# A change to a kernel

A Trainium2 kernel in raw Bass. Each change is traced through the code before it is run; then its result is given, and at the end why.

## The inputs

From the reference program:

~~~python
kernel_name = 'mk_perceiver_d1_seqx_r4_2d76fa'
~~~

The reference program's inputs, by name, type and shape:

~~~text
x: float32 [64, 32, 256]
ctx_1024: float32 [64, 257, 256]
L0_xattn_w_q: float32 [256, 1024]
L0_xattn_w_k: float32 [256, 1024]
L0_xattn_w_v: float32 [256, 1024]
L0_xattn_w_o: float32 [1024, 256]
L0_attn_Wq: float32 [256, 256]
L0_attn_Wk: float32 [256, 256]
L0_attn_Wv: float32 [256, 256]
L0_attn_Wo: float32 [256, 256]
L0_attn_bo: float32 [256]
L0_ffn_w_gate: float32 [704, 256]
L0_ffn_w_up: float32 [704, 256]
L0_ffn_w_down: float32 [256, 704]
~~~

## The kernel

This version passes the check below. Parts that the changes do not touch are left out, as marked.

~~~python
from contextlib import ExitStack
import concourse.bass as bass
from concourse import mybir
P = 128
ALU = mybir.AluOpType
ACT = mybir.ActivationFunctionType
F32 = mybir.dt.float32
U32 = mybir.dt.uint32
BF16 = mybir.dt.bfloat16
AX_X = mybir.AxisListType.X
LN_EPS = 1e-5
MASK_ADD = -10000.0
# ... lines 13 to 20 left out
class Chain:
    def __init__(self, eng, sem, per_tile):
        self.eng, self.sem, self.per_tile = eng, sem, per_tile
    def begin(self, tile):
        self.base, self.n = tile * self.per_tile, 0
    def __call__(self, ins):
        self.n += 1
        assert self.n <= self.per_tile
        ins.then_inc(self.sem, 1)
        self.eng.wait_ge(self.sem, self.base + self.n)
    def later(self, ins):
        self.n += 1
        ins.then_inc(self.sem, 1)
    def sync(self):
        self.eng.wait_ge(self.sem, self.base + self.n)
    def end(self):
        assert self.n == self.per_tile, (self.n, self.per_tile)
def perceiver_layer(nc, x, ctx_1024, xw_q, xw_k, xw_v, xw_o, sw_q, sw_k, sw_v, sw_o, sb_o,
                    w_gate, w_up, w_down, out):
    B, SQ, D = x.shape
    SK = ctx_1024.shape[1]
    XI = xw_q.shape[1]
    F = w_gate.shape[0]
    H = 16
    XD, SD = XI // H, D // H
    N = B * SQ
    T = N // P
    BT = P // SQ
    KD = D // P
    XP = XI // P
    FC = -(-F // P)
    FR = F - (FC - 1) * P
    NB, FB = D // QBLK, F // QBLK
# ... lines 54 to 56 left out
    HT = P // SD
    with ExitStack() as ctx:
        def sb(name, shape, dt=F32):
            return ctx.enter_context(nc.sbuf_tensor(name, shape, dt))
# ... lines 61 to 70 stand in the diff
        ident = sb("ident", [P, P])
        xwq = sb("xwq", [P, KD, XI])
        xwk = sb("xwk", [P, KD, XI])
        xwv = sb("xwv", [P, KD, XI])
        xwo = sb("xwo", [P, XP, D])
        swq, swk, swv, swo = (sb(n, [P, KD, D]) for n in ("swq", "swk", "swv", "swo"))
        bo_rows = sb("bo_rows", [P, D])
        wgT = sb("wgT", [P, KD, F])
        wuT = sb("wuT", [P, KD, F])
        wdT = sb("wdT", [P, FC, D])
        neg_half = sb("neg_half", [P, T])
        key_mask = sb("key_mask", [P, SK])
# ... lines 83 to 88 stand in the diff
        NS = T - 1 - W0
        WB = -(-NBLK // NS)
        WS = WB * QBLK
        w_raw = sb("w_raw", [P, NS * WS])
        w_cur, w_pow, w_xn = sb("w_cur", [P, WS]), sb("w_pow", [P, WS]), sb("w_xn", [P, WS])
        w_amax, w_scale, w_inv = sb("w_amax", [P, WB]), sb("w_scale", [P, WB]), sb("w_inv", [P, WB])
        s_dw, s_wq = sem("weight_steps"), sem("weight_slice_quantised")
        needs_all_keys = sb("needs_all_keys", [P, 1], mybir.dt.int32)
        n_stats, n_mv, n_ve, n_rstd = sb("n_stats", [P, T, 6]), sb("n_mv", [P, T, 2]), sb("n_ve", [P, T]), \
            sb("n_rstd", [P, T])
        n_shift = sb("n_shift", [P, T])
        a_v = sb("a_v", [P, H, SD + 1])
        f_hqT = sb("f_hqT", [P, FC, P])
        s_load, s_known = sem("later_weights_loaded"), sem("needs_all_keys_known")
        s_clear = sem("pads_cleared")
# ... lines 104 to 111 left out
        for at, dst in ((w_gate_at, wgT), (w_up_at, wuT)):
# ... lines 113 to 124 left out
        def statistics(part, step):
# ... lines 126 to 129 left out
            nc.vector.tensor_scalar(n_ve[:, t0:t1], n_mv[:, t0:t1, 1], LN_EPS, None, ALU.add).then_inc(s_n_ve, 1)
# ... lines 131 to 151 left out
        def cross_attention():
            with ExitStack() as st1:
                def psb(name, shape, dt=F32):
                    return st1.enter_context(nc.sbuf_tensor("x_" + name, shape, dt))
# ... lines 156 to 191 left out
                s_s, s_sh, s_e, s_p = sem("scores"), sem("shifted"), sem("exp_ready"), sem("probsT_ready")
# ... lines 193 to 199 left out
                s_fin = sem("bound_steps")
# ... lines 201 to 203 left out
                def sp_program(sp):
# ... lines 205 to 210 left out
                    def load_weight(dst, w, done):
                        sp.dma_start(dst[:], w.rearrange("(c p) n -> p c n", p=P)).then_inc(done, 16)
# ... lines 213 to 224 left out
                    for at, w in ((w_gate_at, w_gate), (w_up_at, w_up)):
                        dst = w_raw[:, at:at + FC * D].rearrange("p (c d) -> p c d", c=FC)
                        sp.dma_start(dst[:, 0:FC - 1, :],
                                     w[0:(FC - 1) * P, :].rearrange("(c p) d -> p c d", p=P)).then_inc(s_w, 16)
                        sp.dma_start(dst[0:FR, FC - 1, :], w[(FC - 1) * P:F, :]).then_inc(s_w, 16)
                    sp.dma_start(w_raw[:, w_down_at:w_down_at + KD * F].rearrange("p (c f) -> p c f", c=KD),
                                 w_down.rearrange("(c p) f -> p c f", p=P)).then_inc(s_w, 16)
                    for dst, w in ((swq, sw_q), (swk, sw_k), (swv, sw_v), (swo, sw_o)):
                        sp.dma_start(dst[:], w.rearrange("(c p) n -> p c n", p=P)).then_inc(s_load, 16)
# ... lines 234 to 238 left out
                def pool_program(pool):
                    def masks():
# ... lines 241 to 243 left out
                        for g in range(HG):
                            rows = slice(g * SQ, (g + 1) * SQ)
# ... lines 246 to 250 left out
                        pool.sem_inc(s_const_ready, 1)
                    def blanks():
# ... lines 253 to 260 left out
                        nc.gpsimd.memset(wdT[:, FC - 1, :], 0.0).then_inc(s_clear, 1)
                        nc.gpsimd.memset(a_v[:], 1.0).then_inc(s_clear, 1)
                        nc.gpsimd.memset(f_hqT[:], 0.0).then_inc(s_clear, 1)
                        nc.gpsimd.memset(key_copies[:], 0.0)
                        step(nc.gpsimd.memset(causal_rows[:], 0.0))
                        step(nc.gpsimd.affine_select(out=causal_rows[0:SQ], in_=causal_rows[0:SQ],
                                                     compare_op=ALU.is_ge, fill=NEG_HUGE, base=0,
                                                     pattern=[[0, BT], [1, SQ]], channel_multiplier=-1))
                        step(nc.gpsimd.affine_select(out=key_copies[:], in_=key_copies[:],
                                                     compare_op=ALU.not_equal, fill=1.0, base=0,
                                                     pattern=[[0, H], [1, SQ]], channel_multiplier=-1))
                        step(nc.gpsimd.affine_select(out=head_rows[:], in_=head_rows[:], compare_op=ALU.is_ge,
# ... lines 273 to 278 stand in the diff
                    nc.gpsimd.affine_select(out=ident[:], in_=ident[:], compare_op=ALU.not_equal, fill=1.0,
                                            base=0, pattern=[[-1, P]], channel_multiplier=1)
                    step(nc.gpsimd.memset(neg_half[:], -0.5))
                    for part, (t0, t1) in enumerate(PARTS):
# ... lines 283 to 291 left out
                def pe_program(pe):
# ... lines 293 to 318 left out
                    def scores(t):
                        pe.wait_ge(s_qc, t + 1)
                        pe.wait_ge(s_kc, t + 1)
                        pe.wait_ge(s_kca, t + 1)
                        for j in range(XP):
                            for b in range(BT):
                                last = nc.tensor.matmul(bank[0][b * SQ:(b + 1) * SQ, j * 2 * SQ:(j + 1) * 2 * SQ],
                                                        qT[:, j, b * SQ:(b + 1) * SQ],
                                                        kb[:, j, b].rearrange("p h k -> p (h k)"),
                                                        start=True, stop=True, tile_position=(0, b * SQ))
                        last.then_inc(s_s, 1)
                    def project_v(t, last_o):
                        if last_o is not None:
                            pe.wait_ge(s_oc, last_o)
                        for half in range(2):
                            for k in range(KD):
                                last = nc.tensor.matmul(bank45[:, half, :], xcT[:, KD + k, :],
                                                        xwv[:, k, half * 512:(half + 1) * 512],
                                                        start=(k == 0), stop=(k == KD - 1))
                        last.then_inc(s_v, 1)
                    def weigh(t, spread):
# ... lines 340 to 344 left out
                        for h in range(H):
                            j, half = h // 2, (h % 2) * XD
                            for b in range(BT):
                                rows = slice(b * SQ, (b + 1) * SQ)
# ... lines 349 to 352 left out
                    def output(t):
                        pe.wait_ge(s_oc, t + 1)
                        for j in range(XP):
                            last = nc.tensor.matmul(bank67[:, 0, 0:D], oT[:, j].rearrange("p b q -> p (b q)"),
                                                    xwo[:, j, :], start=(j == 0), stop=(j == XP - 1))
                        last.then_inc(s_y, 1)
# ... lines 359 to 409 left out
                def act_program(act):
                    def turned(src):
                        return src.rearrange("p (k n) -> p k n", n=P)
                    def copy_xc(t):
                        act.wait_ge(s_t, t + 1)
                        nc.scalar.copy(xcT[:], turned(bank[1][:])).then_inc(s_tc, 1)
                    def copy_q(t):
                        act.wait_ge(s_q, t + 1)
                        act.wait_ge(s_qu, t + 1)
                        nc.scalar.copy(qT[:].rearrange("p (a j) n -> p a (j n)", a=2), bank67[:]).then_inc(s_qc, 1)
# ... lines 420 to 422 left out
                    def copy_v(t):
                        act.wait_ge(s_v, t + 1)
                        nc.scalar.copy(v[:].rearrange("p (a n) -> p a n", a=2), bank45[:]).then_inc(s_vc, 1)
# ... lines 426 to 433 left out
                    def spread_k(t):
                        act.wait_ge(s_k, t + 1)
                        for i in range(2):
                            rows = slice(i * XD, (i + 1) * XD)
# ... lines 438 to 440 left out
                    act.wait_ge(s_c[0], 16 * BT)
# ... lines 442 to 446 left out
                    act.wait_ge(s_c[1], 16 * BT)
# ... lines 448 to 459 left out
                    act.wait_ge(s_c[2], 16 * BT)
# ... lines 461 to 474 left out
                    act.wait_ge(s_clear, 3)
                    for n, (parts, rows, width, dst) in enumerate(groups):
                        act.wait_ge(s_wt, n + 1)
                        nc.scalar.copy(dst, wt_bank[n % len(wt_bank)][0:rows, 0:width]).then_inc(s_wtc, 1)
                def dve_program(dve):
                    def tile_of(buf, t):
                        return buf[:, bass.ds(t, 1), :].rearrange("p o d -> p (o d)")
                    def normalise(t):
                        nc.vector.tensor_scalar(xn[:], tile_of(xall, t), mv[:, bass.ds(t, 1), 0:1].rearrange(
                            "p o e -> p (o e)"), rstd[:, bass.ds(t, 1)], ALU.subtract, ALU.mult).then_inc(s_xn, 1)
                    def spread_k(t):
                        dve.wait_ge(s_k, t + 1)
                        for i in range(2):
                            rows = slice(i * XD, (i + 1) * XD)
# ... lines 489 to 491 left out
                    def softmax_shift(t):
# ... lines 493 to 498 left out
                        nc.vector.tensor_tensor(pr[:], pr[:], pm[:].unsqueeze(2).to_broadcast([P, H, SQ]),
                                                ALU.subtract).then_inc(s_sh, 1)
# ... lines 501 to 522 left out
                    def add_residual(t):
                        dve.wait_ge(s_y, t + 1)
                        nc.vector.tensor_tensor(tile_of(xall, t), bank67[:, 0, 0:D], tile_of(xall, t),
                                                ALU.add).then_inc(s_x1, 1)
# ... lines 527 to 530 left out
                    def row_statistics(part):
# ... lines 532 to 540 left out
                        dve.sem_inc(s_ve, 1)
# ... lines 542 to 565 left out
                    dve.sem_inc(s_x1, 1)
                    dve.sem_inc(s_qu, 1)
# ... lines 568 to 582 left out
                    nc.vector.tensor_copy(reach[:], bank[1][:, 0:XP]).then_inc(s_colc, 1)
# ... lines 584 to 597 left out
                    step.begin(T - 1)
                    softmax_shift(T - 1)
                    softmax_divide(T - 1)
                    turn_probs()
# ... lines 602 to 611 stand in the diff
                    n_step.begin(0)
                    dve.wait_ge(s_n_st, T - 1)
                    statistics(0, n_step)
                    add_residual(T - 1)
                    dve.wait_ge(s_hb, 1)
                    fin(nc.vector.tensor_reduce(tops[0:XP, 1:2], bank[0][0:XP, 0:2], AX_X, ALU.max))
                    dve.sem_inc(s_tops, 1)
# ... lines 619 to 629 left out
                    dve.sem_inc(s_known, 1)
# ... lines 631 to 634 left out
        def all_keys():
            with ExitStack() as st1:
                def psb(name, shape, dt=F32):
                    return st1.enter_context(nc.sbuf_tensor("g_" + name, shape, dt))
# ... lines 639 to 658 left out
                sc = psb("scores", [P, 2, SK])
# ... lines 660 to 693 left out
                def sp_program(sp):
                    with failed(sp):
                        sp.dma_start(xall[:], x_dram).then_inc(s_xl, 16)
                        sp.sem_inc(s_yd, 16)
# ... lines 698 to 715 left out
                def pe_program(pe):
                    with failed(pe):
# ... lines 718 to 726 left out
                        pe.sem_inc(s_ct, 1)
                        with pe.Fori(0, B) as b:
# ... lines 729 to 761 left out
                            def scores(g):
                                for r in range(HG):
                                    h = g * HG + r
                                    last = nc.tensor.matmul(bank[1 + g % 2][r * SQ:(r + 1) * SQ, 0:SK], qz[:, h, :],
                                                            kT[:, h // 2, :], start=True, stop=True,
                                                            tile_position=(0, r * SQ))
                                last.then_inc(s_s, 1)
# ... lines 769 to 795 left out
                def act_program(act):
                    with failed(act):
# ... lines 798 to 802 left out
                        act.sem_inc(s_kvc, 1)
                        act.sem_inc(s_yc, 1)
                        with act.Fori(0, B) as b:
                            act.wait_ge(s_ct, b + 2)
                            nc.scalar.copy(ctxT[:], keys[:, :, 0:SK]).then_inc(s_cc, 1)
                            for n in range(NKV):
                                act.wait_ge(s_kv, b * NKV + n + 1)
                                if n < XP:
                                    nc.scalar.copy(kT[:, n, :], bank45[:, n % 2, 0:SK]).then_inc(s_kvc, 1)
                                else:
                                    c, half = divmod(n - XP, 2)
                                    m = crows(c)
                                    nc.scalar.copy(v[0:m, c, half * VH:(half + 1) * VH],
                                                   bank45[0:m, n % 2, 0:VH]).then_inc(s_kvc, 1)
# ... lines 817 to 831 left out
                            nc.scalar.copy(y[:], bank67[0:SQ, 1, 0:D]).then_inc(s_yc, 1)
                        act.wait_ge(s_n_shift, 3)
                def dve_program(dve):
                    with failed(dve):
# ... lines 836 to 844 left out
                        nc.vector.tensor_scalar(ve[:], mv[:, :, 1], LN_EPS, None, ALU.add).then_inc(s_ve, 1)
                        dve.wait_ge(s_rstd, 1)
                        for t in range(T):
                            if t >= 2:
                                dve.wait_ge(s_xt, t - 1)
                            nc.vector.tensor_scalar(xn[:, t % 2, :], xall[:, t, :], mv[:, t, 0:1], rstd[:, t:t + 1],
                                                    ALU.subtract, ALU.mult).then_inc(s_xn, 1)
# ... lines 852 to 855 left out
                        with dve.Fori(0, B) as b:
                            step.begin(b)
                            dve.wait_ge(s_q, b + 1)
                            for half in range(2):
                                rows = slice(half * XD, (half + 1) * XD)
                                nc.vector.tensor_copy(
                                    qz[rows, :, :].rearrange("p (j o) q -> p o j q", o=2)[:, half],
                                    bank[0][rows, 0:XP * SQ].rearrange("p (j q) -> p j q", j=XP)).then_inc(s_qc, 1)
                            for g in range(G):
# ... lines 865 to 874 left out
                                dve.sem_inc(s_p, 1)
                            step.end()
                        dve.wait_ge(s_yl, 16)
                        nc.vector.tensor_tensor(xall[:].rearrange("p t d -> p (t d)"),
                                                xall[:].rearrange("p t d -> p (t d)"),
                                                xnT[:].rearrange("p k n -> p (k n)"), ALU.add).then_inc(s_x1, 1)
# ... lines 881 to 885 left out
                        n_step = Chain(dve, s_n, 1)
# ... lines 887 to 890 left out
        def rest():
            with ExitStack() as st2:
                def psb(name, shape, dt=F32):
                    return st2.enter_context(nc.sbuf_tensor(name, shape, dt))
# ... lines 895 to 901 stand in the diff
                a_inv = psb("a_inv", [P, H])
                a_o = psb("a_o", [P, D])
                a_oT = psb("a_oT", [P, KD, P])
                a_res = psb("a_res", [P, D])
                f_stats, f_mv, f_ve, f_rstd = psb("f_stats", [P, 6]), psb("f_mv", [P, 2]), psb("f_ve", [P, 1]), \
                    psb("f_rstd", [P, 1])
                f_xn = psb("f_xn", [P, D])
                f_grid_x = psb("f_grid_x", [P, D])
                f_amax_x, f_scale_x, f_inv_x = psb("f_amax_x", [P, NB]), psb("f_scale_x", [P, NB]), psb("f_inv_x", [P, NB])
                f_grid = psb("f_grid", [P, F])
                f_amax, f_scale, f_inv = psb("f_amax", [P, FB]), psb("f_scale", [P, FB]), psb("f_inv", [P, FB])
                f_xq = psb("f_xq", [P, D])
                f_xqT = psb("f_xqT", [P, KD, P])
                f_th = psb("f_tanh", [P, F])
# ... lines 916 to 923 left out
                s_a_qk, s_a_qc, s_a_kb = sem("a_qk_projected"), sem("a_qT_ready"), sem("a_kblocks_ready")
                s_a_v, s_a_vc = sem("a_v_projected"), sem("a_v_ready")
                s_a_s, s_a_sh, s_a_e = sem("a_scores"), sem("a_shifted"), sem("a_exp_ready")
                s_a_st, s_a_begun = sem("a_exp_turned"), sem("a_values_begun")
                s_a_o, s_a_oc = sem("a_out"), sem("a_out_ready")
# ... lines 929 to 935 left out
                s_f_xq, s_f_xt, s_f_xc = sem("f_xq_ready"), sem("f_xq_turned"), sem("f_xqT_ready")
                s_f_g, s_f_u, s_f_th, s_f_h = sem("f_gate"), sem("f_up"), sem("f_tanh_ready"), sem("f_hidden_ready")
                s_f_hq, s_f_ht, s_f_hc = sem("f_hq_ready"), sem("f_hq_turned"), sem("f_hqT_ready")
                s_f_d, s_f_out, s_stored = sem("f_down"), sem("f_out_ready"), sem("out_stored")
                A_STEPS, X_STEPS, F_STEPS = 2, 1 + 2 + 1 + 3 + 2, 2 + 3 + 2
                def steps(eng, step):
                    for t in range(-1, 3):
                        step(t, True, t >= 0, t >= 1, t >= 2, False)
                    with eng.Fori(3, T - 1) as t:
# ... lines 945 to 952 stand in the diff
                        sp.wait_ge(s_f_out, t + 2)
                        sp.dma_start(out_dram[:, bass.ds(t, 1), :].rearrange("p o d -> p (o d)"),
                                     f_out[:]).then_inc(s_stored, 16)
                    sp.wait_ge(s_stored, 16 * T + 16)
                def pool_program(pool):
                    def root(ve, rstd, ready, done, t):
                        pool.wait_ge(ready, t + 1)
                        nc.gpsimd.tensor_tensor(rstd[:], ve[:], neg_half[:, 0:1], ALU.pow).then_inc(done, 1)
                    def rescale_x(t):
                        pool.wait_ge(s_f_xr, t + 1)
                        if not (isinstance(t, int) and t == 0):
                            pool.wait_ge(s_f_xt, t)
                        nc.gpsimd.tensor_tensor(f_xq[:].rearrange("p (n e) -> p n e", e=QBLK),
                                                f_xn[:].rearrange("p (n e) -> p n e", e=QBLK),
                                                f_scale_x[:].unsqueeze(2).to_broadcast([P, NB, QBLK]),
                                                ALU.mult).then_inc(s_f_xq, 1)
                    def residual(t):
                        pool.wait_ge(s_x2, t + 1)
                        nc.gpsimd.tensor_tensor(a_res[:], xall[:, bass.ds(t, 1), :].rearrange("p o d -> p (o d)"),
                                                bo_rows[:], ALU.add).then_inc(s_a_res, 1)
                    def step(t, project, attend, norm, gate, down):
                        if norm:
                            root(f_ve, f_rstd, s_f_ve, s_f_rstd, t - 1)
                        if attend:
                            residual(t)
                        if norm:
                            rescale_x(t - 1)
# ... lines 980 to 996 stand in the diff
                            pe.wait_ge(s_a_sh, shifted)
                        if turned is not None:
                            pe.wait_ge(s_n_xc, turned)
                        pe.wait_ge(s_f_hq, t + 1)
                        for c in range(FC):
                            m = P if c < FC - 1 else FR
                            last = nc.tensor.transpose(h_bank[c // 4][0:m, (c % 4) * P:(c % 4 + 1) * P],
                                                       f_hq[:, c * P:c * P + m], ident[:])
                        last.then_inc(s_f_ht, 1)
                    def turn_xn(t):
                        pe.wait_ge(s_n_xn, t + 1)
                        for k in range(KD):
                            last = nc.tensor.transpose(bank[0][:, k * P:(k + 1) * P], n_xn[:, k * P:(k + 1) * P],
                                                       ident[:])
                        last.then_inc(s_n_xt, 1)
                    def down_product(t, gated):
                        pe.wait_ge(s_f_hc, t + 1)
                        pe.wait_ge(s_f_out, t + 1)
                        if gated is not None:
                            pe.wait_ge(s_f_h, gated)
                        for c in range(FC):
# ... lines 1018 to 1040 stand in the diff
                                                            w[:, k, c0:c1], start=(k == 0), stop=(k == KD - 1))
                            last.then_inc(done, 1)
                    def values(t):
                        pe.wait_ge(s_x2, t + 1)
# ... lines 1045 to 1069 stand in the diff
                        pe.wait_ge(s_a_oc, t + 1)
                        for k in range(KD):
# ... lines 1072 to 1094 stand in the diff
                            project_qk(t + 1)
                        if attend:
                            values(t)
# ... lines 1098 to 1104 stand in the diff
                    steps(pe, step)
                def act_program(act):
                    def turned(src, n):
                        return src.rearrange("p (k n) -> p k n", n=P)[:, 0:n, :]
                    def copy_h(t):
                        act.wait_ge(s_f_ht, t + 1)
                        nc.scalar.copy(f_hqT[0:FR, FC - 1, :], h_bank[1][0:FR, (FC - 5) * P:(FC - 4) * P])
                        if FC > 5:
                            nc.scalar.copy(f_hqT[:, 4:FC - 1, :], turned(h_bank[1], FC - 5))
                        nc.scalar.copy(f_hqT[:, 0:4, :], turned(h_bank[0][:, :], 4)).then_inc(s_f_hc, 1)
                    def normalise_n(t):
# ... lines 1116 to 1120 left out
                        nc.scalar.activation(n_xn[:], xall[:, bass.ds(t, 1), :].rearrange("p o d -> p (o d)"),
                                             ACT.Identity, bias=n_shift[:, bass.ds(t, 1)],
                                             scale=n_rstd[:, bass.ds(t, 1)]).then_inc(s_n_xn, 1)
                    def copy_xn(t):
                        act.wait_ge(s_n_xt, t + 1)
                        nc.scalar.copy(n_xnT[:], turned(bank[0][:, :], KD)).then_inc(s_n_xc, 1)
                    def exp(t):
                        act.wait_ge(s_a_sh, t + 1)
# ... lines 1129 to 1153 stand in the diff
                        nc.scalar.copy(a_oT[:], turned(bank[0][:, :], KD)).then_inc(s_a_otc, 1)
                    def step(t, project, attend, norm, gate, down):
                        if project:
                            normalise_n(t + 1)
                        if gate:
                            copy_xq(t - 2)
                        if gate and not attend:
# ... lines 1161 to 1163 left out
                        if attend:
# ... lines 1165 to 1180 left out
                def dve_program(dve):
                    dve.sem_inc(s_x2, 1)
                    dve.sem_inc(s_f_out, 1)
                    a_step = Chain(dve, s_a, A_STEPS)
                    x_step = Chain(dve, s_fx, X_STEPS)
                    f_step = Chain(dve, s_f, F_STEPS)
# ... lines 1187 to 1190 left out
                    def add_out(t):
                        dve.wait_ge(s_f_d, t + 1)
                        dve.wait_ge(s_stored, 16 * t + 16)
                        nc.vector.tensor_tensor(f_out[:], down_bank, tile_of(t), ALU.add).then_inc(s_f_out, 1)
                    def step(t, project, attend, norm, gate, down):
# ... lines 1196 to 1203 stand in the diff
                            dve.wait_ge(s_a_res, t)
# ... lines 1205 to 1212 stand in the diff
                            x_step(nc.vector.bn_stats(f_stats[:], tile_of(t - 1)))
                            dve.sem_inc(s_f_st, 1)
                            x_step(nc.vector.bn_aggr(f_mv[:], f_stats[:]))
                            nc.vector.tensor_scalar(f_ve[:], f_mv[:, 1:2], LN_EPS, None, ALU.add).then_inc(s_f_ve, 1)
                        if attend:
                            dve.wait_ge(s_a_e, t + 1)
                            nc.vector.transpose(a_sT[:], a_s[:]).then_inc(s_a_st, 1)
                        if norm:
                            if gate:
                                dve.wait_ge(s_f_xq, t - 1)
                            dve.wait_ge(s_f_rstd, t)
                            x_step(nc.vector.tensor_scalar(f_xn[:], tile_of(t - 1), f_mv[:, 0:1], f_rstd[:],
                                                           ALU.subtract, ALU.mult))
                            xv = blocks(f_xn[:])
                            block_scales(nc, x_step, xv, f_amax_x[:], f_scale_x[:], f_inv_x[:])
                            in_units(nc, xv, f_inv_x[:], NB, xv, s_f_xs)
                        if gate:
                            f_step.begin(t - 2)
# ... lines 1231 to 1237 stand in the diff
                        if gate:
                            f_step.sync()
                            dve.wait_ge(s_f_u, t - 1)
                            f_step.later(nc.vector.scalar_tensor_tensor(
                                out=f_h[:], in0=f_h[:], scalar=0.5,
                                in1=bank67[:].rearrange("p a n -> p (a n)")[:, 0:F], op0=ALU.mult, op1=ALU.mult))
                        if norm:
                            from_grid(nc, x_step, f_xn[:], f_grid_x[:])
                        if gate:
                            f_step.sync()
                            dve.sem_inc(s_f_h, 1)
                            f_step.later(nc.vector.tensor_reduce(f_amax[:], blocks(f_h[:]), AX_X, ALU.max,
                                                                 apply_absolute_value=True))
                        if norm:
                            x_step.sync()
                            dve.sem_inc(s_f_xr, 1)
# ... lines 1254 to 1259 left out
                        if attend:
# ... lines 1261 to 1263 left out
                            nc.vector.tensor_tensor(a_o[:].rearrange("p (h d) -> p h d", h=H), heads[:, :, 0:SD],
                                                    a_inv[:].unsqueeze(2).to_broadcast([P, H, SD]),
                                                    ALU.mult).then_inc(s_a_oc, 1)
# ... lines 1267 to 1304 left out
    step(nc.vector.tensor_reduce(amax, w, AX_X, ALU.max, apply_absolute_value=True))
# ... lines 1306 to 1318 left out
    step.later(nc.vector.scalar_tensor_tensor(out=xn, in0=xn, scalar=BELOW_ONE, in1=p2, op0=ALU.mult, op1=ALU.add))
# ... lines 1320 to 1322 left out
def in_units(nc, w, inv, nb, out, done):
    nc.vector.scalar_tensor_tensor(out=out, in0=w, scalar=BELOW_ONE,
                                   in1=inv.unsqueeze(2).to_broadcast([P, nb, QBLK]),
                                   op0=ALU.mult, op1=ALU.mult).then_inc(done, 1)
def to_grid(nc, step, xn, square):
    step.later(nc.vector.scalar_tensor_tensor(out=xn, in0=square, scalar=GRID_BASE, in1=xn,
                                              op0=ALU.add, op1=ALU.subtract))
def from_grid(nc, step, xn, square):
    step.sync()
    step.later(nc.vector.scalar_tensor_tensor(out=xn, in0=square, scalar=GRID_BASE, in1=xn,
                                              op0=ALU.add, op1=ALU.subtract))
def rescale(nc, step, xn, scale, nb, out, done):
    step.sync()
    nc.vector.tensor_tensor(out, xn, scale.unsqueeze(2).to_broadcast([P, nb, QBLK]), ALU.mult).then_inc(done, 1)
# ... lines 1337 to 1363 left out
~~~

## The check

Each version is built for the chip and then run in the instruction-level simulator with its race detector on. The run must end, and the outputs must be finite and agree with the reference within bounds. A version can fail by a data race, a semaphore race, a deadlock, NaN or inf, wrong values, a read of memory that it has not written, or a refusal by the build. The simulator fills memory that was never written with NaN and refuses most reads of bytes that still belong to an earlier tile. The race detector takes semaphore waits and drains, with what follows from them, as order. Queue order serves between TensorE's matmuls and transposes, except in the row-tile case below; on another engine it does not order a compute instruction's write after an earlier compute instruction's read, whatever the distance. It also counts as data races, when nothing orders them, two engines on one PSUM bank and 32-partition quadrant, reads included; two matmuls from different row tiles of one tiling mode into one bank and quadrant; and two Pool instructions in which different Q7 cores both read or both write the same 16 partitions, the cores being counted from each operand's start partition. A wait on an engine's compute instruction covers its earlier compute instructions. Most reads of SBUF or PSUM bytes last written under another tensor's name are refused, padding included.

## Change 1, to the kernel above

~~~diff
--- before.py
+++ after.py
@@ -61,10 +61,10 @@
         def sem(name):
             return ctx.enter_context(nc.semaphore(name))
         bank = [ctx.enter_context(nc.psum_tensor(f"bank{i}", [P, 512], F32)) for i in range(2)]
-        bank2345 = ctx.enter_context(nc.psum_tensor("bank2345", [P, 4, 512], F32))
-        bank += [bank2345[:, 0, :], bank2345[:, 1, :]]
-        bank45 = bank2345[:, 2:4, :]
-        bank67 = ctx.enter_context(nc.psum_tensor("bank67", [P, 2, 512], F32))
+        bank234567 = ctx.enter_context(nc.psum_tensor("bank234567", [P, 6, 512], F32))
+        bank += [bank234567[:, 0, :], bank234567[:, 1, :]]
+        bank2345 = bank234567[:, 0:4, :]
+        bank45, bank67 = bank234567[:, 2:4, :], bank234567[:, 4:6, :]
         x_dram = x.rearrange("b s d -> (b s) d").rearrange("(t p) d -> p t d", p=P)
         out_dram = out.rearrange("b s d -> (b s) d").rearrange("(t p) d -> p t d", p=P)
         y_scratch = nc.dram_tensor("y_scratch", (N, D), F32, kind="Internal").ap()
@@ -83,6 +83,7 @@
         causal_rows = sb("causal_rows", [P, BT, SQ], BF16)
         key_copies = sb("key_copies", [P, H, SQ], BF16)
         head_rows = sb("head_rows", [P, HT])
+        odd_rows = sb("odd_rows", [P, 2])
         xall = sb("xall", [P, T, D])
         NBLK = 2 * FC * NB + KD * FB
         W0 = 2
@@ -273,6 +274,7 @@
                                                      fill=0.0, base=0, pattern=[[-SD, HT]], channel_multiplier=1))
                         step(nc.gpsimd.affine_select(out=head_rows[:], in_=head_rows[:], compare_op=ALU.is_ge,
                                                      fill=0.0, base=SD - 1, pattern=[[SD, HT]], channel_multiplier=-1))
+                        pool.sem_inc(s_clear, 1)
                     step = Chain(pool, s_const, 8 + HG + 2 + 2 - 1)
                     step.begin(0)
                     step(nc.gpsimd.memset(ident[:], 0.0))
@@ -602,10 +604,13 @@
                     add_residual(T - 2)
                     watch_queries(T - 1)
                     step.end()
-                    fin = Chain(dve, s_fin, 5)
+                    fin = Chain(dve, s_fin, 6)
                     fin.begin(0)
                     fin(nc.vector.tensor_tensor(reach[:], reach[:], q_top[:], ALU.mult))
                     dve.sem_inc(s_reach, 1)
+                    dve.wait_ge(s_clear, 4)
+                    fin(nc.vector.tensor_reduce(odd_rows[:], head_rows[:].rearrange("p (a i) -> p i a", i=2), AX_X,
+                                                ALU.add))
                     watch_context(T - 1)
                     take_stats(T - 2)
                     n_step = Chain(dve, s_n, 2)
@@ -895,7 +900,8 @@
                 n_xn = psb("n_xn", [P, D])
                 n_xnT = psb("n_xnT", [P, KD, P])
                 a_qT = psb("a_qT", [P, KD, P])
-                a_kb = psb("a_kblocks", [P, KD, BT, HT, SQ])
+                a_kb = psb("a_kblocks", [P, KD, BT, 2, SQ])
+                s_a_opened = sem("a_scores_opened")
                 a_s = psb("a_s", [P, H, SQ])
                 a_sT = psb("a_sT", [P, H, SQ])
                 a_m = psb("a_m", [P, H])
@@ -945,8 +951,14 @@
                         step(t, True, True, True, True, True)
                     for t in range(T - 1, T + 3):
                         step(t, False, t < T, t <= T, t <= T + 1, True)
-                h_bank = (bank[2], bank[0][:, 2 * P:])
-                down_bank = bank45[:, 1, 2 * P:2 * P + D]
+                RG = P // 32
+                HW = KD * 2 * SQ
+                gate_bank, up_bank = bank234567[:, 0:2, :], bank67
+                h_bank = (bank45[:, 0, :], bank[0][:, 2 * P:])
+                qk_bank = bank45[:, 1, :]
+                xq_bank = down_bank = gate_bank[:, 1, 2 * P:2 * P + D]
+                v_bank = bank[1][:, 0:D]
+                score_heads = [8 * j + 2 * r + i for r in range(RG) for j in range(KD) for i in range(2)]
                 def sp_program(sp):
                     sp.sem_inc(s_stored, 16)
                     with sp.Fori(0, T) as t:
@@ -980,17 +992,25 @@
                     pool.wait_ge(s_load, 16 * 5)
                     steps(pool, step)
                 def pe_program(pe):
-                    def scores(t):
-                        nc.tensor.matmul(bank[2][:], causal_rows[:].rearrange("p b q -> p (b q)"),
-                                         key_copies[:].rearrange("p h k -> p (h k)"), start=True, stop=False)
+                    def scores(t, consumed):
+                        if consumed is not None:
+                            pe.wait_ge(s_f_h, consumed)
+                        for r in range(RG):
+                            nc.tensor.matmul(bank234567[:, 2 + r, 0:HW], causal_rows[:].rearrange("p b q -> p (b q)"),
+                                             key_copies[:, 0:HW // SQ].rearrange("p h k -> p (h k)"),
+                                             start=True, stop=False)
                         pe.wait_ge(s_a_kb, t + 1)
                         pe.wait_ge(s_a_qc, t + 1)
+                        pe.sem_inc(s_a_opened, 1)
                         for j in range(KD):
-                            for b in range(BT):
-                                last = nc.tensor.matmul(bank[2][b * SQ:(b + 1) * SQ, j * HT * SQ:(j + 1) * HT * SQ],
-                                                        a_qT[:, j, b * SQ:(b + 1) * SQ],
-                                                        a_kb[:, j, b].rearrange("p h k -> p (h k)"),
-                                                        start=False, stop=(j == KD - 1), tile_position=(0, b * SQ))
+                            for r in range(RG):
+                                rows = slice(r * 32, (r + 1) * 32)
+                                for b in range(BT):
+                                    last = nc.tensor.matmul(
+                                        bank234567[b * SQ:(b + 1) * SQ, 2 + r, j * 2 * SQ:(j + 1) * 2 * SQ],
+                                        a_qT[rows, j, b * SQ:(b + 1) * SQ],
+                                        a_kb[rows, j, b].rearrange("p h k -> p (h k)"),
+                                        start=False, stop=(j == KD - 1), tile_position=(r * 32, b * SQ))
                         last.then_inc(s_a_s, 1)
                     def turn_h(t, shifted, turned):
                         if shifted is not None:
@@ -1018,23 +1038,25 @@
                             last = nc.tensor.matmul(down_bank, f_hqT[:, c, :], wdT[:, c, :],
                                                     start=(c == 0), stop=(c == FC - 1))
                         last.then_inc(s_f_d, 1)
-                    def turn_xq(t, projected):
-                        if projected:
-                            pe.wait_ge(s_a_vc, t + 3)
-                        else:
+                    def turn_xq(t, added):
+                        if not (isinstance(t, int) and t == 0):
                             pe.wait_ge(s_f_h, t)
+                        if added is not None:
+                            pe.wait_ge(s_f_out, added)
                         pe.wait_ge(s_f_xq, t + 1)
                         for k in range(KD):
-                            last = nc.tensor.transpose(bank67[:, 1, k * P:(k + 1) * P], f_xq[:, k * P:(k + 1) * P],
+                            last = nc.tensor.transpose(xq_bank[:, k * P:(k + 1) * P], f_xq[:, k * P:(k + 1) * P],
                                                        ident[:])
                         last.then_inc(s_f_xt, 1)
-                    def gate_up(t, added):
+                    def gate_up(t, added, shifted):
                         pe.wait_ge(s_f_xc, t + 1)
                         if not (isinstance(t, int) and t == 0):
                             pe.wait_ge(s_f_h, t)
                         if added is not None:
                             pe.wait_ge(s_f_out, added)
-                        for w, dst, done in ((wgT, bank45, s_f_g), (wuT, bank67, s_f_u)):
+                        for w, dst, done in ((wgT, gate_bank, s_f_g), (wuT, up_bank, s_f_u)):
+                            if w is wuT and shifted is not None:
+                                pe.wait_ge(s_a_sh, shifted)
                             for k in range(KD):
                                 for c0, c1 in ((0, 512), (512, F)):
                                     last = nc.tensor.matmul(dst[:, c0 // 512, 0:c1 - c0], f_xqT[:, k, :],
@@ -1045,25 +1067,25 @@
                         pe.wait_ge(s_a_vc, t + 1)
                         pe.wait_ge(s_a_st, t + 1)
                         pe.sem_inc(s_a_begun, 1)
-                        for h in range(H):
+                        for n, h in enumerate(score_heads):
                             for b in range(BT):
                                 rows = slice(b * SQ, (b + 1) * SQ)
                                 last = nc.tensor.matmul(bank[1][rows, h * (SD + 1):(h + 1) * (SD + 1)],
-                                                        a_sT[rows, h, :], a_v[rows, h, :], start=True, stop=True,
+                                                        a_sT[rows, n, :], a_v[rows, h, :], start=True, stop=True,
                                                         tile_position=(b * SQ, b * SQ))
                         last.then_inc(s_a_o, 1)
                     def project_qk(t):
                         pe.wait_ge(s_n_xc, t + 1)
                         for c, (w, j) in enumerate(((swq, 0), (swq, 1), (swk, 0), (swk, 1))):
                             for k in range(KD):
-                                last = nc.tensor.matmul(bank[3][:, c * P:(c + 1) * P], w[:, k, j * P:(j + 1) * P],
+                                last = nc.tensor.matmul(qk_bank[:, c * P:(c + 1) * P], w[:, k, j * P:(j + 1) * P],
                                                         n_xnT[:, k, :], start=(k == 0), stop=(k == KD - 1))
                         last.then_inc(s_a_qk, 1)
-                    def project_v(t, hidden):
-                        if hidden is not None:
-                            pe.wait_ge(s_f_h, hidden)
+                    def project_v(t, weighed):
+                        if weighed is not None:
+                            pe.wait_ge(s_a_oc, weighed)
                         for k in range(KD):
-                            last = nc.tensor.matmul(bank67[:, 1, D:2 * D], n_xnT[:, k, :], swv[:, k, :],
+                            last = nc.tensor.matmul(v_bank, n_xnT[:, k, :], swv[:, k, :],
                                                     start=(k == 0), stop=(k == KD - 1))
                         last.then_inc(s_a_v, 1)
                     def turn_o(t):
@@ -1072,23 +1094,25 @@
                             last = nc.tensor.transpose(bank[0][:, k * P:(k + 1) * P], a_o[:, k * P:(k + 1) * P],
                                                        ident[:])
                         last.then_inc(s_a_ot, 1)
-                    def output(t):
+                    def output(t, copied):
                         pe.wait_ge(s_a_otc, t + 1)
+                        if copied is not None:
+                            pe.wait_ge(s_a_vc, copied)
                         for k in range(KD):
                             last = nc.tensor.matmul(bank[1][:, 0:D], a_oT[:, k, :], swo[:, k, :],
                                                     start=(k == 0), stop=(k == KD - 1))
                         last.then_inc(s_a_y, 1)
                     def step(t, project, attend, norm, gate, down):
                         if attend:
-                            scores(t)
+                            scores(t, t - 2 if down else None)
                         if gate:
-                            turn_xq(t - 2, attend)
+                            turn_xq(t - 2, t - 2 if down else None)
                         if norm:
-                            output(t - 1)
+                            output(t - 1, t + 1 if attend else None)
                         if project:
                             turn_xn(t + 1)
                         if gate:
-                            gate_up(t - 2, t - 2 if down else None)
+                            gate_up(t - 2, t - 2 if down else None, t + 1 if attend else None)
                         if down:
                             turn_h(t - 3, t + 1 if attend else None, t + 2 if project else None)
                         if project:
@@ -1098,7 +1122,7 @@
                         if down:
                             down_product(t - 3, t - 1 if gate else None)
                         if project:
-                            project_v(t + 1, t - 1 if gate else None)
+                            project_v(t + 1, t + 1 if attend else None)
                         if attend:
                             turn_o(t)
                     pe.wait_ge(s_load, 16 * 5)
@@ -1129,25 +1153,25 @@
                         nc.scalar.activation(a_s[:], a_s[:], ACT.Exp).then_inc(s_a_e, 1)
                     def copy_xq(t):
                         act.wait_ge(s_f_xt, t + 1)
-                        nc.scalar.copy(f_xqT[:], turned(bank67[:, 1, :], KD)).then_inc(s_f_xc, 1)
+                        nc.scalar.copy(f_xqT[:], turned(xq_bank, KD)).then_inc(s_f_xc, 1)
                     def tanh(t):
                         act.wait_ge(s_f_g, t + 1)
-                        nc.scalar.activation(f_th[:], bank45[:].rearrange("p a n -> p (a n)")[:, 0:F], ACT.Tanh,
+                        nc.scalar.activation(f_th[:], gate_bank[:].rearrange("p a n -> p (a n)")[:, 0:F], ACT.Tanh,
                                              scale=0.5).then_inc(s_f_th, 1)
                     def grid(scaled, out, ready, done, t):
                         act.wait_ge(ready, t + 1)
                         nc.scalar.activation(out, scaled, ACT.Square, scale=GRID_SLOPE).then_inc(done, 1)
                     def copy_qk(t):
                         act.wait_ge(s_a_qk, t + 1)
-                        nc.scalar.mul(a_qT[:], turned(bank[3][:, :], KD), D ** -0.5).then_inc(s_a_qc, 1)
-                        for h in range(HT):
+                        nc.scalar.mul(a_qT[:], turned(qk_bank, KD), D ** -0.5).then_inc(s_a_qc, 1)
+                        for i in range(2):
                             last = nc.scalar.activation(
-                                a_kb[:, :, :, h, :], bank[3][:, KD * P:].rearrange("p (j b k) -> p j b k", j=KD, b=BT),
-                                ACT.Copy, scale=head_rows[:, h:h + 1])
+                                a_kb[:, :, :, i, :], qk_bank[:, KD * P:].rearrange("p (j b k) -> p j b k", j=KD, b=BT),
+                                ACT.Copy, scale=odd_rows[:, i:i + 1])
                         last.then_inc(s_a_kb, 1)
                     def copy_v(t):
                         act.wait_ge(s_a_v, t + 1)
-                        nc.scalar.copy(a_v[:, :, 0:SD], bank67[:, 1, D:2 * D].rearrange("p (h d) -> p h d", h=H))\
+                        nc.scalar.copy(a_v[:, :, 0:SD], v_bank.rearrange("p (h d) -> p h d", h=H))\
                             .then_inc(s_a_vc, 1)
                     def copy_oT(t):
                         act.wait_ge(s_a_ot, t + 1)
@@ -1196,8 +1220,9 @@
                         if attend:
                             a_step.begin(t)
                             dve.wait_ge(s_a_s, t + 1)
-                            a_scores = bank[2][:].rearrange("p (h k) -> p h k", h=H)
-                            a_step.later(nc.vector.tensor_reduce(a_m[:], a_scores, AX_X, ALU.max))
+                            a_scores = bank234567[:, 2:2 + RG, 0:HW].rearrange("p r (n k) -> p r n k", k=SQ)
+                            a_step.later(nc.vector.tensor_reduce(a_m[:].rearrange("p (r n) -> p r n", r=RG), a_scores,
+                                                                 AX_X, ALU.max))
                         if norm:
                             x_step.begin(t - 1)
                             dve.wait_ge(s_a_y, t)
@@ -1205,8 +1230,10 @@
                             x_step.later(nc.vector.tensor_tensor(tile_of(t - 1), bank[1][:, 0:D], a_res[:], ALU.add))
                         if attend:
                             a_step.sync()
-                            nc.vector.tensor_tensor(a_s[:], a_scores, a_m[:].unsqueeze(2).to_broadcast([P, H, SQ]),
-                                                    ALU.subtract).then_inc(s_a_sh, 1)
+                            nc.vector.tensor_tensor(
+                                a_s[:].rearrange("p (r n) k -> p r n k", r=RG), a_scores,
+                                a_m[:].rearrange("p (r n) -> p r n", r=RG).unsqueeze(3).to_broadcast(
+                                    [P, RG, H // RG, SQ]), ALU.subtract).then_inc(s_a_sh, 1)
                         if norm:
                             x_step.sync()
                             dve.sem_inc(s_x2, 1)
@@ -1231,7 +1258,7 @@
                             dve.wait_ge(s_f_th, t - 1)
                             f_step.later(nc.vector.scalar_tensor_tensor(
                                 out=f_h[:], in0=f_th[:], scalar=1.0,
-                                in1=bank45[:].rearrange("p a n -> p (a n)")[:, 0:F], op0=ALU.add, op1=ALU.mult))
+                                in1=gate_bank[:].rearrange("p a n -> p (a n)")[:, 0:F], op0=ALU.add, op1=ALU.mult))
                         if norm:
                             dve.wait_ge(s_f_xg, t)
                             to_grid(nc, x_step, f_xn[:], f_grid_x[:])
~~~

### Trace

1. The hunks, in order.
 - PSUM: six banks become one tensor, bank234567 (indices 0 to 5 are physical banks 2 to 7). bank2345, bank45 and bank67 become views of it.
 - odd_rows [P, 2] is new in SBUF.
 - Pool adds `pool.sem_inc(s_clear, 1)` after head_rows.
 - fin goes from 5 to 6 steps, with `dve.wait_ge(s_clear, 4)` and a reduce into odd_rows.
 - a_kb shrinks from HT to 2 heads per block; s_a_opened is new.
 - Bank map: gate on 2 and 3, up on 6 and 7, h on 4 and bank0, qk on 5, xq and down on the upper half of 3, v on bank1.
 - scores: four row groups into banks 4 to 7, opened by a causal matmul each.
 - turn_xq, gate_up and project_v get moved banks and new waits, project_qk a moved bank, output a new wait, and values a new head order.
 - ACT: copy_xq, tanh, copy_qk and copy_v read the new places.
 - DVE: the max and the shift read four banks; the gate multiply reads gate_bank.

2. Shapes. project_qk uses j = 0, 1 for each weight, so KD = 2 and D = 256; with H = 16, SD = 16 and HT = 8. RG = 4. The 32x32 tiles of `tile_position=(r * 32, b * SQ)` fit SQ = 32, BT = 4. Then HW = 2·2·32 = 128, and score_heads has 4·2·2 = 16 entries.

3. odd_rows. Is it written before copy_qk reads it, and with the right values? head_rows[p, h] is 1 for p // 16 == h. "p (a i) -> p i a" summed over a gives 1 where (p // 16) % 2 == i. The reduce waits for s_clear 4. Pool's fourth printed increment follows the step-checked selects of head_rows, and Pool's three memset increments come earlier in the same program. The reduce is inside fin, whose call waits for it. The input is plain SBUF and legal on VectorE. It closes, as far as the printed lines go.

4. Head order. Rows 32r to 32r+31 of chunk j hold heads 8j+2r and 8j+2r+1. odd_rows masks one of them per i, so column j·64 + i·32 of bank 4+r is head 8j+2r+i. The DVE view places it at n = 4r+2j+i, and score_heads lists r, j, i in that nesting. values reads a_sT[rows, n] with a_v[rows, h] and writes head h. The mapping agrees. The causal opening uses key_copies[:, 0:4], 128 columns, matching HW.

5. Row tiles. Do two row tiles meet in one bank and quadrant? Group r writes only index 2+r, thus banks 4, 5, 6 and 7 for r = 0 to 3. The four b of one group are column tiles in separate quadrants. The Trainium skill (PSUM) asks for separation of row tiles by bank, and this has it. The opening matmuls are full-height, another mode. Between them and the tiled ones stand two waits and the s_a_opened increment.

6. The opening writes against the earlier users of banks 4 to 7. Old code opened bank[2] (bank 2) while qk lived in bank[3]; they were separate. Now `qk_bank = bank45[:, 1, :]` is bank234567[:, 3], physical bank 5, and the r = 1 opening is `bank234567[:, 2 + r, 0:HW]`, also index 3. Is ACT's read of qk finished by then? copy_qk reads qk_bank twice over: the scaled copy of columns 0 to 255 into a_qT, then two masked copies of columns 256 to 511 into a_kb, ending with s_a_kb.

7. First trips by hand on PE. steps calls step(-1, project only): turn_xn(0), project_qk(0) writing all 512 columns of bank 5 and raising s_a_qk to 1, then project_v(0, None), because attend is False. project_v adds no wait and writes bank1. Next, step(0, True, True, False, False, False) begins with scores(0, None), since down is False. The `consumed` wait is skipped. The four openings go out immediately, the second one with start=True into bank 5, columns 0 to 127.

8. Does any line hold that opening until copy_qk(0) is done? `pe.wait_ge(s_a_kb, t + 1)` and `pe.wait_ge(s_a_qc, t + 1)` would, but they stand after the loop of openings. PE's waits since project_qk(0) are none. The last one before it, s_n_xc 1, comes from copy_xn(0), before s_a_qk exists. So PE may write bank 5 while ACT waits on s_a_qk or reads the bank. Queue order on PE only orders it after project_qk. Nothing orders it with ScalarE.

9. Correction to a possible narrowing: the fault is not only overlapping bytes. Even the masked copies of columns 256 to 511 share bank 5 and all quadrants with the opening, and the Trainium skill on PSUM says that a TensorE write and a ScalarE read of one bank and quadrant collide at any columns. Columns 0 to 127, the first q chunk, would also be overwritten by the causal values.

10. Middle trip, t = 5. Between project_qk(5) in step 4 and scores(5) come values(4), down_product(1), project_v(5) and turn_o(4). Their waits (s_a_vc, s_a_st, s_f_hc, s_a_oc, and the s_f_h one) may or may not imply copy_qk(5), depending on ACT's order in lines left out. The first trip needs none of those lines.

11. Another place: project_qk(1) in step 0 writes bank 5 while DVE may still read scores(0). gate_up's s_a_sh wait is absent there because gate is False. Only s_n_xc 2 stands before it, and whether copy_xn(1) follows exp(0) on ACT lies in lines left out.

12. Other banks, briefly. up waits for s_a_sh before 6 and 7, and turn_h waits for `shifted` before bank 4. output waits for s_a_vc t+2 − 1 = t+1 before overwriting bank1, and project_v waits for s_a_oc. These waits name increments of earlier work, with no cycle seen: gate_up's wait for s_a_sh follows scores of the same step.

13. Weighing. The bank 5 conflict between scores(0)'s r = 1 opening and copy_qk(0) has no ordering line and is met at the first attended step, before any output exists. The wrong q values would follow from it, but the unordered access is what the detector meets first. The forecast is a data race.

Verdict before the run: it fails with a data race (chance of passing: 4 in 100).

### Result

The version failed with a data race.

~~~text
PsumBankConflict: PSUM bank conflict (core 0): Activation READ(bank234567) and the earlier PE WRITE(bank234567) both use PSUM bank 5, partitions 0-31, and nothing orders them: the earlier instruction is PE instruction #2365 and engine Activation is only synchronized with PE instructions through #2361.
Prior Instruction I-1174 :  PE Matmult out=[dt.float32@bank234567_set+1536:[[3072, 128], [1, 128]]] in=[dt.bfloat16@key_copies_set:[[512, 128], [1, 128]], dt.bfloat16@causal_rows_set:[[128, 128], [1, 128]]] start_tensor_calc=True stop_tensor_calc=False tile_size=(128, 128) tile_position=(0, 0) 
Current Instruction I-2273 : ACT Activation wait:S[a_qk_projected]>=1 out=[dt.float32@a_qT_set:[[256, 128], [1, 256]]] in=[dt.float32@bank234567_set+1536:[[3072, 128], [1, 256]], 0, 0.0625, 0] func=ActivationFunctionType.Identity  update:S[a_qT_ready]++1
~~~

## Trying a fix

Steps 6 to 8 found it: PE #2365, the r = 1 opening, and `copy_qk(0)` share bank 5 at offset 1536, while Activation is ordered with PE only through #2361. The `s_a_kb` wait belongs before the openings; `project_qk`, step 11, needs an `s_a_sh` wait.

~~~diff
--- before.py
+++ after.py
@@ -996,9 +996,9 @@
                         if consumed is not None:
                             pe.wait_ge(s_f_h, consumed)
+                        pe.wait_ge(s_a_kb, t + 1)
                         for r in range(RG):
                             nc.tensor.matmul(bank234567[:, 2 + r, 0:HW], causal_rows[:].rearrange("p b q -> p (b q)"),
                                              key_copies[:, 0:HW // SQ].rearrange("p h k -> p (h k)"),
                                              start=True, stop=False)
-                        pe.wait_ge(s_a_kb, t + 1)
                         pe.wait_ge(s_a_qc, t + 1)
                         pe.sem_inc(s_a_opened, 1)
@@ -1075,5 +1075,7 @@
                                                         tile_position=(b * SQ, b * SQ))
                         last.then_inc(s_a_o, 1)
-                    def project_qk(t):
+                    def project_qk(t, shifted):
+                        if shifted is not None:
+                            pe.wait_ge(s_a_sh, shifted)
                         pe.wait_ge(s_n_xc, t + 1)
                         for c, (w, j) in enumerate(((swq, 0), (swq, 1), (swk, 0), (swk, 1))):
@@ -1117,5 +1119,5 @@
                             turn_h(t - 3, t + 1 if attend else None, t + 2 if project else None)
                         if project:
-                            project_qk(t + 1)
+                            project_qk(t + 1, t + 1 if attend else None)
                         if attend:
                             values(t)
~~~

The `s_a_kb` increment is on the last masked copy, so its wait covers every ScalarE read of bank 5 before an opening. The `s_a_sh` wait names the shift of scores already issued, so neither wait should close a cycle, and no count changes. The remaining risk is a second fault: `project_v` now waits for `s_a_oc`, and the ScalarE order around `copy_v` is left out. A pass is more likely than not. Chance of passing: 72 in 100.

The patched version passed the check.

The run confirms that the two moved or added waits leave no reported race and close no cycle; a chip was not tried. Moving `pe.wait_ge(s_a_kb, t + 1)` cures the fault and gives up the overlap of the openings with `copy_qk`, also for the three openings that do not touch bank 5. The `s_a_qc` wait below is redundant, as it was before the patch, since a wait for `s_a_kb` on the last masked copy covers the earlier scaled copy. The hunk in `project_qk` was not tested alone, and "needs an `s_a_sh` wait" is a guess, since it rests on left-out ScalarE lines.

## Why change 1 failed

Two engines must not meet in one PSUM bank and quadrant unordered; the check states this, and so does the Trainium skill on PSUM. Before the change the opening wrote bank 2 and q and k lay in bank 3, so waits below the opening were enough. Such a collision gives an error status and mostly wrong read data, and the opening can also overwrite q columns 0 to 127 before ScalarE has read them.

The trace in hindsight. Steps 6 to 9 decided it, and the result bears them out.

Step 10 rightly leaves the middle trip open, since it rests on left-out ScalarE lines. Its list of waits leaves out s_x2 in `values` and s_f_out in `down_product`.

Step 11's doubt was not reported by the failing run. The patched version closes it with `pe.wait_ge(s_a_sh, shifted)` in `project_qk`; whether the order was really open depends on left-out ScalarE lines. The step's "Only s_n_xc 2 stands before it" overlooks the wait of `turn_xn(1)` for s_n_xn 2, which also comes from ScalarE and leaves the doubt as it was.

Step 12 holds in what it says of gate_up: its wait for s_a_sh t + 1 follows scores(t) of the same step.

To carry over. When PSUM uses are remapped, list for each physical bank every TensorE write, accumulation openings included, and every read or write by another engine of what was there before. Then check that something orders those accesses before the first new write in a quadrant they share, and not only before the matmuls that need the data.
